# A change to a kernel

A Trainium2 kernel in Tile for eight cores. Each change is traced through the code before it is run; then its result is given, and at the end why.

## The inputs

From the reference program:

~~~python
kernel_name = 'mk_prb_d1_jaxref_r8_33c943'
~~~

The reference program's inputs, by name, type and shape, before any split over the cores:

~~~text
L0_attn_hidden_states: bfloat16 [16, 512, 128]
L0_attn_Wq: bfloat16 [128, 128]
L0_attn_bq: bfloat16 [128]
L0_attn_Wk: bfloat16 [32, 128]
L0_attn_bk: bfloat16 [32]
L0_attn_Wv: bfloat16 [32, 128]
L0_attn_bv: bfloat16 [32]
L0_attn_Wo: bfloat16 [128, 128]
L0_attn_bo: bfloat16 [128]
L0_ffn_w_gate: bfloat16 [352, 128]
L0_ffn_w_up: bfloat16 [352, 128]
L0_ffn_w_down: bfloat16 [128, 352]
~~~

## The kernel

This version passes the check below.

~~~python
import numpy as np
import ml_dtypes
import concourse.bass as bass
from concourse.libnrt import PhysicalAddress, get_dma_mask_from_physical, logical_to_physical_core_id
from concourse import mybir
DT = mybir.dt
F32, BF16, F16, U16, U32 = DT.float32, DT.bfloat16, DT.float16, DT.uint16, DT.uint32
A = mybir.AluOpType
AF = mybir.ActivationFunctionType
AX = mybir.AxisListType.X
SEQ, D, NB = 512, 128, 2
I, IB = 352, 22
EPS = 1e-5
SC = 1.0 / float(np.sqrt(8.0))
BETA = 2.0
DEN_LO = 1e-30
RAW_HI = 75.0 * float(np.sqrt(8.0))
ET = mybir.EngineType
def input_shard_spec():
    return {"L0_attn_hidden_states": (("core_a", "core_b", "hbm"), None, None)}
def _rope_table():
    inv = 1.0 / 10000.0 ** (np.arange(0, 8, 2, dtype=np.float32) / 8)
    pos = np.arange(SEQ, dtype=np.float32)
    ang = pos[:, None] * inv[None, :].astype(np.float32)
    s, c = np.sin(ang), np.cos(ang)
    t = np.concatenate([c, c, -s, s], -1).astype(np.float32)
    return np.ascontiguousarray(t.reshape(128, 4 * 16))
def kernel(tc, ins, outs):
    nc = tc.nc
    dve, act, pool, pe, sync = nc.vector, nc.scalar, nc.gpsimd, nc.tensor, nc.sync
    x_d = ins["L0_attn_hidden_states"]
    W = {k: ins["L0_attn_" + k] for k in ("Wq", "bq", "Wk", "bk", "Wv", "bv", "Wo", "bo")}
    wg_d, wu_d, wd_d = (ins["L0_ffn_w_" + k] for k in ("gate", "up", "down"))
    out_d = outs[0]
    ident_d = nc.inline_tensor(np.eye(128).astype(ml_dtypes.bfloat16), name="c_ident")
    rope_d = nc.inline_tensor(_rope_table(), name="c_rope")
    with (
        tc.tile_pool(name="const", bufs=1) as cp,
        tc.tile_pool(name="work", bufs=2) as wp,
        tc.tile_pool(name="psum", bufs=1, space=bass.MemoryType.PSUM) as pp,
    ):
        recv = cp.tile([128, 8, NB, 4, 128], BF16, name="recv")
        with tc.collective(replica_groups=[list(range(8))], shared_outs=[recv[:]], sems=3) as cc:
            if True:
                emit(tc, cc, cp, wp, pp, recv, nc, dve, act, pool, pe, sync, x_d, W, wg_d, wu_d, wd_d, out_d, ident_d, rope_d)
def emit(tc, cc, cp, wp, pp, recv, nc, dve, act, pool, pe, sync, x_d, W, wg_d, wu_d, wd_d, out_d, ident_d, rope_d):
    def side(shape, dt, name):
        return pp.tile(shape, dt, name=name, tag="side", bufs=2)
    def sring(name, shape=(128, 1024), dt=F32):
        return pp.tile(list(shape), dt, name=name, tag="S", bufs=2)
    ident = cp.tile([128, 128], BF16, name="ident")
    rope = cp.tile([128, 4, 16], F32, name="rope")
    xb = [cp.tile([128, 4, 128], BF16, name=f"xb{b}") for b in range(NB)]
    wq_sb = cp.tile([128, 128], BF16, name="wq_sb")
    wkv_sb = cp.tile([64, 128], BF16, name="wkv_sb")
    wo_sb = cp.tile([128, 128], BF16, name="wo_sb")
    b4 = cp.tile([4, 192], BF16, name="b4")
    bq4 = cp.tile([4, 128], BF16, name="bq4")
    bo1 = cp.tile([1, 128], BF16, name="bo1")
    wgu_sb = cp.tile([88, 8, 128], BF16, name="wgu_sb")
    wd_sb = cp.tile([128, I], BF16, name="wd_sb")
    def ld_x(b):
        sync.dma_start(out=xb[b][:], in_=x_d[b, :, :].rearrange("(p j) d -> p j d", j=4))
    def row4(v):
        return v[:].rearrange("(p n) -> p n", p=1).to_broadcast([4, v.shape[0]])
    warm = cp.tile([128, 1], F32, name="warm")
    dve.memset(warm[:], 0.0)
    act.activation(warm[:], warm[:], AF.Exp)
    ld_x(0)
    sync.dma_start(out=ident[:], in_=ident_d[:, :])
    sync.dma_start(out=wq_sb[:], in_=W["Wq"][:, :])
    sync.dma_start(out=wkv_sb[0:32, :], in_=W["Wk"][:, :])
    sync.dma_start(out=wkv_sb[32:64, :], in_=W["Wv"][:, :])
    sync.dma_start(out=rope[:], in_=rope_d[:, :].rearrange("p (j c) -> p j c", j=4))
    sync.dma_start(out=bq4[:], in_=row4(W["bq"]))
    sync.dma_start(out=b4[:, 128:160], in_=row4(W["bk"]))
    sync.dma_start(out=b4[:, 160:192], in_=row4(W["bv"]))
    sync.dma_start(out=wgu_sb[:, 0:4, :], in_=wg_d[:, :].rearrange("(c p) k -> p c k", p=88))
    sync.dma_start(out=wgu_sb[:, 4:8, :], in_=wu_d[:, :].rearrange("(c p) k -> p c k", p=88))
    ld_x(1)
    sync.dma_start(out=wd_sb[:], in_=wd_d[:, :])
    sync.dma_start(out=wo_sb[:], in_=W["Wo"][:, :])
    sync.dma_start(out=bo1[:], in_=W["bo"][:].rearrange("(p n) -> p n", p=1))
    mhalf = cp.tile([128, 4], F32, name="mhalf")
    cmat = cp.tile([128, 128], F32, name="cmat")
    ones = cp.tile([128, 128], BF16, name="ones")
    ones_f = cp.tile([128, 128], F32, name="ones_f")
    ident16 = cp.tile([128, 128], F16, name="ident16")
    ident4 = cp.tile([128, 128], F32, name="ident4")
    ones_pad = cp.tile([128, 56], BF16, name="ones_pad")
    q_pad = [cp.tile([128, 4, 16, 32], BF16, name=f"q_pad{b}") for b in range(NB)]
    k_pad = [cp.tile([128, 4, 2, 4, 32], BF16, name=f"k_pad{b}") for b in range(NB)]
    vpad = [cp.tile([128, 4, 4, 56], BF16, name=f"vpad{b}") for b in range(NB)]
    def zero(eng, t, pat):
        eng.memset(t.rearrange(pat).bitcast(F32), 0.0)
    pool.memset(mhalf[:], -0.5)
    zero(dve, q_pad[0][:], "p j h d -> p (j h d)")
    dve.memset(cmat[:], BETA / (8.0 * SEQ))
    zero(pool, k_pad[0][:], "p j r g d -> p (j r g d)")
    zero(pool, vpad[0][:], "p j g d -> p (j g d)")
    for r in range(2):
        pool.memset(k_pad[0][:, :, r, r::2, 8:9], 1.0)
    def late_consts():
        zero(pool, q_pad[1][:], "p j h d -> p (j h d)")
        zero(pool, k_pad[1][:], "p j r g d -> p (j r g d)")
        zero(pool, vpad[1][:], "p j g d -> p (j g d)")
        for r in range(2):
            pool.memset(k_pad[1][:, :, r, r::2, 8:9], 1.0)
    wqkvT = cp.tile([128, 192], BF16, name="wqkvT")
    def centre(w, n, nm):
        acc = cp.tile([128, 1], F32, name=f"cacc_{nm}")
        junk = wp.tile([128, 128], BF16, name="cjunk")
        act.activation(junk[0:n, :], w[:], AF.Copy, scale=-1.0 / D, accum_out=acc[0:n, :])
        act.activation(w[:], w[:], AF.Identity, bias=acc[0:n, :])
    woT = cp.tile([128, 128], BF16, name="woT")
    def prep_wo():
        ps = side([128, 128], BF16, "wops")
        wop = wp.tile([128, 128], BF16, name="wop")
        dve.tensor_copy(
            wop[:].rearrange("p (r a c) -> p a r c", r=2, a=2), wo_sb[:].rearrange("p (a r c) -> p a r c", r=2, a=2)
        )
        pe.transpose(ps[:], wop[:], ident[:])
        dve.tensor_copy(woT[:], ps[:])
    brow4 = cp.tile([4, 4, 192], BF16, name="brow4")
    def prep_bias():
        act.copy(
            b4[:, 0:128].rearrange("p (h g d) -> p g h d", g=4, h=4), bq4[:].rearrange("p (g h d) -> p g h d", g=4, h=4)
        )
        for j in range(4):
            act.activation(brow4[:, j, :], b4[:], AF.Copy, scale=ident4[0:4, j : j + 1])
    wguT = cp.tile([128, 2, 352], F16, name="wguT")
    wdT = cp.tile([128, 3, 128], BF16, name="wdT")
    def grid_v(a, shape, nm):
        v = wp.tile(shape, F32, name=f"v_{nm}", tag="wv", bufs=3)
        dve.tensor_scalar(v[:].bitcast(U32), a.bitcast(U32), 0x7F800000, 0x00400000, A.bitwise_and, A.bitwise_or)
        dve.tensor_scalar(v[:], v[:], 1.5, float(2**22), A.max, A.mult)
        return v
    def grid_q(a, v):
        pool.tensor_tensor(a, a, v[:], A.add)
        pool.tensor_tensor(a, a, v[:], A.subtract)
    def wscale(src, shape_b, nm, mulfin):
        bm = wp.tile(shape_b, F32, name=f"bm_{nm}", tag="wbm")
        dve.tensor_reduce(bm[:], src, AX, A.max, apply_absolute_value=True)
        s = wp.tile(shape_b, F32, name=f"s_{nm}", tag="wsc")
        dve.tensor_scalar(s[:], bm[:], 1.0 / 6.0, 1e-12, A.mult, A.max)
        r = wp.tile(shape_b, F32, name=f"r_{nm}", tag="wr")
        dve.reciprocal(r[:], s[:])
        dve.tensor_scalar(r[:], r[:], 1.0 - 2.0**-21, None, A.mult)
        if mulfin != 1.0:
            dve.tensor_scalar(s[:], s[:], mulfin, None, A.mult)
        return s, r
    wq16, wst = {}, {}
    def w_scale(w):
        if w == "d":
            src, n, nb = wd_sb[:].rearrange("p (b i) -> p b i", i=16), 128, IB
        else:
            src, n, nb = wgu_sb[:, 4 * w : 4 * w + 4, :].rearrange("p c (b i) -> p (c b) i", i=16), 88, 32
        s, r = wscale(src, [n, nb], f"w{w}", 0.5 if w == "d" else 1.0)
        a = wp.tile([n, nb, 16], F32, name="wa", tag="wa", bufs=3)
        pool.tensor_tensor(a[:], src, r[:].unsqueeze(2).to_broadcast([n, nb, 16]), A.mult)
        wst[w] = (a, s, n, nb)
    def w_v(w):
        a, s, n, nb = wst[w]
        v = grid_v(a[:], [n, nb, 16], f"w{w}")
        grid_q(a[:], v)
        if w == "d":
            wq = wp.tile([128, 352], BF16, name="wdq", tag="wdq")
            o = wq[:].rearrange("p (i b) -> p b i", b=IB)
        else:
            wq = wp.tile([88, 4, 128], F16, name="wq16", tag="wq16")
            o = wq[:].rearrange("p c (b i) -> p (c b) i", i=16)
        pool.tensor_tensor(o, a[:], s[:].unsqueeze(2).to_broadcast([n, nb, 16]), A.mult)
        wq16[w] = wq
    def w_tr(w):
        ps = side([128, 352], F16, "wgps")
        for c in range(4):
            pe.transpose(ps[:, 88 * c : 88 * c + 88], wq16[w][:, c, :], ident16[0:88, 0:88])
        dve.tensor_copy(wguT[:, w, :].rearrange("p (i b) -> p i b", b=IB), ps[:].rearrange("p (b i) -> p i b", i=16))
    def wd_tr():
        ps = side([128, 3, 128], BF16, "wdps")
        for c, n in enumerate((128, 128, 96)):
            pe.transpose(ps[0:n, c, :], wq16["d"][:, 128 * c : 128 * c + n], ident[:])
        dve.tensor_copy(wdT[:, 0:2, :], ps[:, 0:2, :])
        dve.tensor_copy(wdT[0:96, 2, :], ps[0:96, 2, :])
    st = [dict() for _ in range(NB)]
    now = [0]
    def front(b, fast):
        S = st[b]
        xps = side([128, 512], BF16, "xps")
        for j in range(4):
            pe.transpose(xps[:, 128 * j : 128 * j + 128], xb[b][:, j, :], ident[:])
        stats = wp.tile([128, 4, 6], F32, name="stats")
        mv = cp.tile([128, 4, 2], F32, name=f"mv{b}")
        for j in range(4):
            dve.bn_stats(stats[:, j, :], xb[b][:, j, :])
        for j in range(4):
            dve.bn_aggr(mv[:, j, :], stats[:, j, :])
        ve = wp.tile([128, 4], F32, name="ve")
        dve.tensor_scalar(ve[:], mv[:, :, 1], EPS, None, A.add)
        rstd = cp.tile([128, 4], F32, name=f"rstd{b}")
        pool.tensor_tensor(rstd[:], ve[:], mhalf[:], A.pow)
        sd = wp.tile([128, 4], BF16, name="sd")
        pool.tensor_tensor(sd[:], ve[:], rstd[:], A.mult)
        rp = wp.tile([128, 4, 16], F32, name="rp")
        pool.tensor_tensor(rp[:], rope[:], rstd[:].unsqueeze(2).to_broadcast([128, 4, 16]), A.mult)
        S.update(mv=mv, rstd=rstd)
        if fast:
            dve.tensor_copy(ident4[:], ident[:])
            centre(wq_sb, 128, "q")
        xT = wp.tile([128, 512], BF16, name="xT")
        (act.copy if fast else dve.tensor_copy)(xT[:], xps[:])
        if fast:
            centre(wkv_sb, 64, "kv")
            ps = side([128, 192], BF16, "wps")
            pe.transpose(ps[:, 0:128], wq_sb[:], ident[:])
            pe.transpose(ps[:, 128:192], wkv_sb[:], ident[0:64, 0:64])
            act.copy(
                wqkvT[:, 0:128].rearrange("p (h g d) -> p g h d", g=4, h=4),
                ps[:, 0:128].rearrange("p (g h d) -> p g h d", g=4, h=4),
            )
            act.copy(wqkvT[:, 128:192], ps[:, 128:192])
            prep_bias()
            xcentre(b)
            xq_a(b)
            pool.tensor_copy(ident16[:], ident[:])
            late_consts()
        yield
        yield
        yield
        yield
        sps = side([4, 128], BF16, "sps4")
        pe.transpose(sps[:], sd[:], ident[:])
        sdT = wp.tile([4, 128], BF16, name="sdT")
        (act.copy if fast else dve.tensor_copy)(sdT[:], sps[:])
        yield
        yield
        if fast:
            t = sring("qkvps", (128, 4, 256))
            parts = [(t, 0, 4)]
        else:
            parts = [(None, 0, 2), (None, 2, 2)]
        t1 = wp.tile([128, 4, 20, 8], BF16, name="t1")
        t2 = wp.tile([128, 4, 20, 8], BF16, name="t2")
        for t, j0, nj in parts:
            if t is None:
                t = side([128, 2, 256], F32, "qkvps1")
            for j in range(nj):
                pe.matmul(
                    t[:, j, 0:192], xT[:, 128 * (j0 + j) : 128 * (j0 + j) + 128], wqkvT[:], start=(j % 2 == 0),
                    stop=False, skip_group_check=True,
                )
            for j in range(nj):
                pe.matmul(
                    t[:, j, 0:192], sdT[:], brow4[:, j0 + j, :], start=False, stop=(j % 2 == 1), skip_group_check=True
                )
            js = slice(j0, j0 + nj)
            qk = t[:, :, 0:160].rearrange("p j (h d) -> p j h d", d=8)
            for lo, hi in ((16, 20), (0, 16)) if fast else ((0, 20),):
                n = hi - lo
                dve.tensor_tensor(
                    t1[:, js, lo:hi, :], qk[:, :, lo:hi, :], rp[:, js, 0:8].unsqueeze(2).to_broadcast([128, nj, n, 8]),
                    A.mult,
                )
                for o in range(2):
                    dve.tensor_tensor(
                        t2[:, js, lo:hi, 4 * o : 4 * o + 4], qk[:, :, lo:hi, 1 - o :: 2],
                        rp[:, js, 8 + 4 * o : 12 + 4 * o].unsqueeze(2).to_broadcast([128, nj, n, 4]), A.mult,
                    )
                if fast and lo:
                    k_add(b, t1, t2, dve)
            if fast:
                for j in range(4):
                    act.activation(
                        vpad[b][:, j, :, 24:32], t[:, j, 160:192].rearrange("p (g d) -> p g d", d=8), AF.Copy,
                        scale=rstd[:, j : j + 1],
                    )
            else:
                dve.tensor_tensor(
                    vpad[b][:, js, :, 24:32], t[:, :, 160:192].rearrange("p j (g d) -> p j g d", d=8),
                    rstd[:, js].unsqueeze(2).unsqueeze(2).to_broadcast([128, nj, 4, 8]), A.mult,
                )
            yield
            yield
            yield
        if not fast:
            k_add(b, t1, t2, dve)
        dve.tensor_tensor(q_pad[b][:, :, :, 0:8], t1[:, :, 0:16, :], t2[:, :, 0:16, :], A.add)
        yield
        yield
        yield
        ss = wp.tile([128, 4, 20], F32, name="ss")
        kps = side([128, 4], F32, "kps")
        kr = wp.tile([128, 4], F32, name="kr")
        for r in range(2):
            dve.tensor_reduce(
                ss[:, :, 16 + r : 20 : 2], k_pad[b][:, :, r, r::2, 0:8], AX, A.add, apply_absolute_value=True
            )
        for j in range(4):
            pe.matmul(kps[:], cmat[:], ss[:, j, 16:20], start=(j == 0), stop=(j == 3))
        kT = cp.tile([128, 2, 512], BF16, name=f"kT{b}")
        qT = cp.tile([128, 4, 512], BF16, name=f"qT{b}")
        for r in range(2):
            kq = side([128, 512], BF16, "kTps")
            for j in range(4):
                pe.transpose(kq[:, 128 * j : 128 * j + 128], k_pad[b][:, j, r, :, :], ident[:])
            (act.copy if fast else dve.tensor_copy)(kT[:, r, :], kq[:])
            yield
        dve.tensor_reduce(ss[:, :, 0:16], q_pad[b][:, :, :, 0:8], AX, A.add, apply_absolute_value=True)
        dve.tensor_scalar(kr[:], kps[:], -1.0, None, A.mult)
        dve.tensor_tensor(
            q_pad[b][:, :, :, 8].rearrange("p j (h g) -> p j h g", g=4),
            ss[:, :, 0:16].rearrange("p j (h g) -> p j h g", g=4),
            kr[:].unsqueeze(1).unsqueeze(1).to_broadcast([128, 4, 4, 4]),
            A.mult,
        )
        S.update(kT=kT, qT=qT)
        yield
        yield
        yield
        for h in range(4):
            q_tr(b, h, act.copy if fast and h % 2 else dve.tensor_copy)
            yield
            yield
    def k_add(b, t1, t2, eng):
        for r in range(2):
            eng.tensor_tensor(
                k_pad[b][:, :, r, r::2, 0:8], t1[:, :, 16 + r : 20 : 2, :], t2[:, :, 16 + r : 20 : 2, :], A.add
            )
    def q_tr(b, h, cpy):
        qT = st[b]["qT"]
        ps = side([128, 512], BF16, "qTps")
        for j in range(4):
            pe.transpose(
                ps[:, 128 * j : 128 * j + 128], q_pad[b][:, j, 4 * h : 4 * h + 4, :], ident[:]
            )
        cpy(qT[:, h, :], ps[:])
    def mk_units(b):
        u = [(0, (h,), 0, 512) for h in range(4)]
        if b == 0:
            return u + [(j, (h,), 0, 512) for j in range(1, 4) for h in range(4)]
        for lo in (0, 256):
            u += [(j, (2 * hp, 2 * hp + 1), lo, 256) for j in range(1, 4) for hp in range(2)]
        return u
    units = [mk_units(b) for b in range(NB)]
    NSPEC = 7
    def s_mm(b, n, g, o):
        S = st[b]
        j, hs, lo, w = units[b][n]
        p0 = 64 * (g // 2)
        r = S["qT"][p0 : p0 + 64, hs[0] : hs[0] + len(hs), lo : lo + w]
        pe.matmul(
            o, S["kT"][p0 : p0 + 64, g % 2, 128 * j : 128 * j + 128], r, start=True, stop=True, tile_position=(p0, 0)
        )
    def pv(b, n, g, P):
        j, hs, lo, w = units[b][n]
        half, gg = g % 2, g // 2
        bank = st[b]["XY"][half]
        nq, dq = (gg, 2 + gg) if half == 0 else (2 + gg, gg)
        last = n == len(units[b]) - 1
        for i, h in enumerate(hs):
            o = 24 - 8 * h
            for pos, wgt in ((nq, vpad[b][:, j, g, o : o + 32]), (dq, ones_pad[:, o : o + 32])):
                pe.matmul(
                    bank[32 * pos : 32 * pos + 32, lo : lo + w], wgt, P[:, i * w : i * w + w], start=(n == 0), stop=last,
                    skip_group_check=True, tile_position=(0, 32 * pos),
                )
    halves = [(b, n, half) for b in range(NB) for n in range(len(units[b])) for half in range(2)]
    def attention():
        pend = []
        def flush(k):
            for _ in range(min(k, len(pend))):
                b, n, half, P = pend.pop(0)
                if n == 0 and half == 0:
                    st[b]["XY"] = [pp.tile([128, 512], F32, name=f"{nm}{b}", tag=nm) for nm in "XY"]
                for gg in range(2):
                    pv(b, n, 2 * gg + half, P[:, 512 * gg : 512 * gg + 512])
        def s_half(k):
            b, n, half = halves[k]
            t = sring("sps")
            for gg in range(2):
                s_mm(b, n, 2 * gg + half, t[:, 512 * gg : 512 * gg + 512])
            return t
        cur = s_half(0)
        for k, (b, n, half) in enumerate(halves):
            P = wp.tile([128, 1024], BF16, name="P", tag="P", bufs=10)
            act.activation(P[:], cur[:], AF.Exp, scale=SC)
            pend.append((b, n, half, P))
            nxt = s_half(k + 1) if k + 1 < len(halves) else None
            while pend[0][0] != b:
                flush(1)
            late = b == 1 and n < 3
            if late:
                if len(pend) > 6:
                    flush(1)
            else:
                flush(max(0, min(2, len(pend) - 1)))
            cur = nxt
            if n == NSPEC - 1 and half == 1:
                flush(len(pend))
                repair(b, k + 1, cur)
            yield k
        flush(len(pend))
        yield len(halves)
    def check_high(b):
        S = st[b]
        sq = wp.tile([128, 4, 20, 8], BF16, name="sq")
        for r in range(2):
            kk = k_pad[b][:, :, r, r::2, 0:8]
            pool.tensor_tensor(sq[:, :, 16 + r : 20 : 2, :], kk, kk, A.mult)
        pool.tensor_tensor(sq[:, :, 0:16, :], q_pad[b][:, :, :, 0:8], q_pad[b][:, :, :, 0:8], A.mult)
        yield
        s2 = wp.tile([128, 4, 20], F32, name="s2")
        dve.tensor_reduce(s2[:], sq[:], AX, A.add)
        km = wp.tile([128, 4], F32, name="km")
        dve.tensor_reduce(km[:], s2[:, :, 16:20].rearrange("p j g -> p g j"), AX, A.max)
        yield
        ps = side([128, 128], F32, "kmps")
        pe.transpose(ps[0:4, :], km[:], ident4[:])
        kx = wp.tile([4, 4], F32, name="kx")
        dve.tensor_reduce(kx[:, 0:1], ps[0:4, :], AX, A.max)
        dve.tensor_scalar(kx[:], ident4[0:4, 0:4], kx[:, 0:1], None, A.mult)
        yield
        ps2 = side([128, 4], F32, "kmps2")
        pe.matmul(ps2[:], ones_f[0:4, :], kx[:], start=True, stop=True)
        k2 = wp.tile([128, 4], F32, name="k2")
        dve.tensor_scalar(k2[:], ps2[:], 1.02, None, A.mult)
        u2 = wp.tile([128, 4, 16], F32, name="u2")
        dve.tensor_tensor(
            u2[:].rearrange("p j (h g) -> p j h g", g=4),
            s2[:, :, 0:16].rearrange("p j (h g) -> p j h g", g=4),
            k2[:].unsqueeze(1).unsqueeze(1).to_broadcast([128, 4, 4, 4]),
            A.mult,
        )
        c2 = wp.tile([128, 4, 16], F32, name="c2")
        dve.tensor_scalar(c2[:], q_pad[b][:, :, :, 8], -1.0, RAW_HI, A.mult, A.add)
        dve.tensor_tensor(c2[:], c2[:], c2[:], A.mult)
        dve.tensor_tensor(u2[:], u2[:], c2[:], A.is_gt)
        fl = cp.tile([128, 2], F32, name=f"fl{b}")
        dve.tensor_reduce(fl[:, 0:1], u2[:].rearrange("p j h -> p (j h)"), AX, A.max)
        S["fl"] = fl
        yield
    def check_low(b):
        S = st[b]
        mn = wp.tile([128, 1], F32, name="mn")
        dve.tensor_reduce(mn[64:128, :], S["XY"][0][64:128, :], AX, A.min)
        dve.tensor_reduce(mn[0:64, :], S["XY"][1][0:64, :], AX, A.min)
        dve.tensor_scalar(S["fl"][:, 1:2], mn[:], DEN_LO, None, A.is_lt)
    def check_flag(b):
        S = st[b]
        ps = side([1, 2], F32, "flps")
        pe.matmul(ps[:], ones_f[:, 0:1], S["fl"][:], start=True, stop=True)
        m = wp.tile([1, 1], F32, name="flm")
        dve.tensor_reduce(m[:], ps[:], AX, A.max)
        fi = cp.tile([1, 1], DT.int32, name=f"fi{b}")
        dve.tensor_scalar(fi[:], m[:], 1.0, None, A.min)
        S["fi"] = fi
    def repair(b, k, cur):
        S = st[b]
        r = nc.values_load(S["fi"][0:1, 0:1], engines=(ET.PE, ET.Activation, ET.DVE), min_val=0, max_val=1)
        with tc.If(r != 0):
            mx = wp.tile([128, 4, 16], F32, name="mx", bufs=1)
            for j in range(4):
                for h in range(4):
                    for g in range(4):
                        ps = side([128, 512], F32, "mxps")
                        pe.matmul(
                            ps[:], S["qT"][32 * g : 32 * g + 8, h, 128 * j : 128 * j + 128],
                            S["kT"][32 * g : 32 * g + 8, g % 2, :], start=True, stop=True, tile_position=(32 * g, 0),
                        )
                        dve.tensor_reduce(mx[:, j, 4 * h + g : 4 * h + g + 1], ps[:], AX, A.max)
            dve.tensor_scalar(q_pad[b][:, :, :, 8], mx[:], -1.0, None, A.mult)
            for h in range(4):
                q_tr(b, h, dve.tensor_copy)
            for n in range(NSPEC):
                for g in range(4):
                    ps = side([128, 512], F32, "redo")
                    s_mm(b, n, g, ps[:])
                    P = wp.tile([128, 512], BF16, name="Pr")
                    act.activation(P[:], ps[:], AF.Exp, scale=SC)
                    pv(b, n, g, P[:])
            bb, n, half = halves[k]
            for gg in range(2):
                s_mm(bb, n, 2 * gg + half, cur[:, 512 * gg : 512 * gg + 512])
    def evacuate(b, lo, w):
        S = st[b]
        X, Y = S["XY"]
        sl = slice(lo, lo + w)
        den = wp.tile([128, w], F32, name="den", tag=f"den{w}")
        num = wp.tile([128, w], F32, name="num", tag=f"num{w}")
        dve.tensor_copy(den[0:64, :], X[64:128, sl])
        dve.tensor_copy(num[0:64, :], X[0:64, sl])
        dve.tensor_copy(den[64:128, :], Y[0:64, sl])
        dve.tensor_copy(num[64:128, :], Y[64:128, sl])
        return den, num
    def ctx(b, lo, w, dn, eng):
        S = st[b]
        den, num = dn
        cT = wp.tile([128, w], BF16, name="cT", tag=f"cT{w}")
        for o in range(0, w, 128):
            dve.reciprocal(den[:, o : o + 128], den[:, o : o + 128])
            eng.tensor_tensor(cT[:, o : o + 128], num[:, o : o + 128], den[:, o : o + 128], A.mult)
        S[f"cT{lo}"] = cT
    def grid16(a, shape, nm):
        v = wp.tile(shape, F16, name=f"v16_{nm}", tag=f"v16_{nm}")
        dve.tensor_scalar(v[:].bitcast(U16), a.bitcast(U16), 0x7C00, 0x0200, A.bitwise_and, A.bitwise_or)
        dve.tensor_scalar(v[:], v[:], 1.5, 512.0, A.max, A.mult)
        t = wp.tile(shape, F16, name=f"t16_{nm}", tag=f"t16_{nm}")
        dve.tensor_tensor(t[:], a, v[:], A.add)
        dve.tensor_tensor(t[:], t[:], v[:], A.subtract)
        return t
    def xcentre(b):
        S = st[b]
        xc = wp.tile([128, 4, 128], F32, name="xc")
        for j in range(4):
            dve.tensor_scalar(xc[:, j, :], xb[b][:, j, :], S["mv"][:, j, 0:1], None, A.subtract)
        x4 = xc[:].rearrange("p j (b i) -> p j b i", i=16)
        bm = wp.tile([128, 4, 8], F32, name="xbm")
        dve.tensor_reduce(bm[:], x4, AX, A.max, apply_absolute_value=True)
        S.update(x4=x4, bm=bm)
    def xq_a(b):
        S = st[b]
        rstd, x4, bm = S["rstd"], S["x4"], S["bm"]
        rb = rstd[:].unsqueeze(2).to_broadcast([128, 4, 8])
        s = wp.tile([128, 4, 8], F32, name="xs")
        pool.tensor_tensor(s[:], bm[:], rb, A.mult)
        dve.tensor_scalar(s[:], s[:], 1.0 / 6.0, 1e-12, A.mult, A.max)
        r = wp.tile([128, 4, 8], F32, name="xr")
        dve.reciprocal(r[:], s[:])
        pool.tensor_tensor(r[:], r[:], rb, A.mult)
        a = wp.tile([128, 4, 8, 16], F32, name="xa")
        pool.tensor_tensor(a[:], x4, r[:].unsqueeze(3).to_broadcast([128, 4, 8, 16]), A.mult)
        S.update(xa=a, xs=s)
    def xq_v(b):
        S = st[b]
        a, s = S["xa"], S["xs"]
        v = grid_v(a[:], [128, 4, 8, 16], "x")
        grid_q(a[:], v)
        xq = wp.tile([128, 4, 8, 16], F16, name="xq")
        pool.tensor_tensor(xq[:], a[:], s[:].unsqueeze(3).to_broadcast([128, 4, 8, 16]), A.mult)
        S["xq"] = xq
    def xq_tr(b):
        S = st[b]
        ps = side([128, 512], F16, "xqps")
        for j in range(4):
            pe.transpose(ps[:, 128 * j : 128 * j + 128], S["xq"][:, j, :, :].rearrange("p b i -> p (b i)"), ident16[:])
        xqT = wp.tile([128, 512], F16, name="xqT")
        dve.tensor_copy(xqT[:], ps[:])
        S["xqT"] = xqT
    def gate_up(b, j):
        S = st[b]
        if j == 0:
            S["h2"] = wp.tile([128, 4, 352], F32, name="h2")
        if now[0] in (12, 44):
            yield
        gp = side([128, 352], F32, "gps")
        xT = S["xqT"][:, 128 * j : 128 * j + 128]
        pe.matmul(gp[:], xT, wguT[:, 0, :], start=True, stop=True)
        yield
        th = wp.tile([128, 352], F32, name="th")
        act.activation(th[:], gp[:], AF.Tanh, scale=0.5)
        up = side([128, 352], F32, "ups")
        pe.matmul(up[:], xT, wguT[:, 1, :], start=True, stop=True)
        dve.scalar_tensor_tensor(th[:], th[:], 1.0, gp[:], A.add, A.mult)
        dve.tensor_tensor(S["h2"][:, j, :], th[:], up[:], A.mult)
        yield
    def h_scale(b, j0, nj):
        S = st[b]
        h2 = S["h2"][:, j0 : j0 + nj, :]
        if j0 == 0:
            S["hq"] = wp.tile([128, 4, 352], BF16, name="hq")
        bm = wp.tile([128, nj, IB], F32, name="hbm")
        dve.tensor_reduce(bm[:], h2.rearrange("p j (i b) -> p j b i", b=IB), AX, A.max, apply_absolute_value=True)
        s = wp.tile([128, nj, IB], F32, name="hs")
        dve.tensor_scalar(s[:], bm[:], 1.0 / 6.0, 2e-12, A.mult, A.max)
        r = wp.tile([128, nj, IB], F32, name="hr")
        dve.reciprocal(r[:], s[:])
        a = wp.tile([128, nj, 352], F16, name="ha")
        pool.tensor_tensor(
            a[:].rearrange("p j (i b) -> p j i b", b=IB),
            h2.rearrange("p j (i b) -> p j i b", b=IB),
            r[:].unsqueeze(2).to_broadcast([128, nj, 16, IB]),
            A.mult,
        )
        sb = wp.tile([128, nj, IB], BF16, name="hsb")
        dve.tensor_copy(sb[:], s[:])
        S[f"ha{j0}"] = (a, sb)
    def h_v(b, j0, nj):
        S = st[b]
        a, sb = S[f"ha{j0}"]
        q = grid16(a[:], [128, nj, 352], "h")
        pool.tensor_tensor(
            S["hq"][:, j0 : j0 + nj, :].rearrange("p j (i b) -> p j i b", b=IB),
            q[:].rearrange("p j (i b) -> p j i b", b=IB),
            sb[:].unsqueeze(2).to_broadcast([128, nj, 16, IB]),
            A.mult,
        )
    def hq_tr(b, c):
        S = st[b]
        if c == 0:
            S["hqT"] = wp.tile([128, 3, 512], BF16, name="hqT")
        n = (128, 128, 96)[c]
        ps = side([128, 512], BF16, "hqps")
        for j in range(4):
            pe.transpose(ps[0:n, 128 * j : 128 * j + 128], S["hq"][:, j, 128 * c : 128 * c + n], ident[:])
        dve.tensor_copy(S["hqT"][0:n, c, :], ps[0:n, :])
    out_sb = [cp.tile([128, 4, 128], BF16, name=f"out_sb{b}") for b in range(NB)]
    def final_base(b, js):
        S = st[b]
        ps = side([128, 4, 128], F32, "fps")
        for j in js:
            mm = lambda l, r, s=False: pe.matmul(ps[:, j, :], l, r, start=s, stop=False, skip_group_check=True)
            mm(ident[:], xb[b][:, j, :], j == js[0])
            mm(ones[0:1, :], bo1[:])
            for c, n in enumerate((128, 128, 96)):
                mm(S["hqT"][0:n, c, 128 * j : 128 * j + 128], wdT[0:n, c, :])
        return ps
    def final_wo(b, js, ps, cpy):
        cT = st[b][f"cT{128 * js[0]}"]
        for i, j in enumerate(js):
            pe.matmul(
                ps[:, j, :], cT[:, 128 * i : 128 * i + 128], woT[:], start=False, stop=(j == js[-1]), skip_group_check=True
            )
        cpy(out_sb[b][:, js[0] : js[-1] + 1, :], ps[:, js[0] : js[-1] + 1, :])
    def send(b, js, sem):
        jl, jh = js[0], js[-1] + 1
        for arm in tc.SwitchCoreId([ET.Pool], n=256):
            rank = arm.logical % 8
            dst = logical_to_physical_core_id(arm.logical - rank, arm.node_id_4)
            to = PhysicalAddress.from_phys(dst, node_id=arm.node_id_4)
            mask = get_dma_mask_from_physical(arm.pa.phys, dst)
            cc.remote_dma(
                recv[:, rank, b, jl:jh, :], out_sb[b][:, jl:jh, :], remote_sem=cc.sems[sem], pid=to.pnc,
                routing_id=to.rid, dma_engine_mask=mask,
            )
            if rank == 0:
                total = 0
                for r in range(8):
                    src = logical_to_physical_core_id(arm.logical + r, arm.node_id_4)
                    total += bin(get_dma_mask_from_physical(src, dst)).count("1")
                cc.wait_inc(cc.sems[sem], total, acquire=[recv[:, :, b, jl:jh, :]])
    pid = sync.partition_id()
    def store(b, js):
        jl, jh = js[0], js[-1] + 1
        dst = out_d[:, :, :].rearrange("(r b) (p j) d -> b p r j d", b=NB, j=4)[b]
        with tc.If(pid == 0):
            for r in (0, 4):
                sync.dma_start(
                    out=dst[:, r : r + 4, jl:jh, :].rearrange("p r j d -> p r (j d)"),
                    in_=recv[:, r : r + 4, b, jl:jh, :].rearrange("p r j d -> p r (j d)"),
                )
    def chain_ffn():
        xq_v(0)
        w_scale(0)
        yield 1
        w_scale(1)
        yield 4
        w_v(0)
        xq_tr(0)
        yield 2
        w_v(1)
        yield 5
        w_tr(0)
        yield 5
        w_tr(1)
        yield 1
        for j in range(4):
            yield from gate_up(0, j)
            if j == 1:
                h_scale(0, 0, 2)
        h_v(0, 0, 2)
        h_scale(0, 2, 2)
        yield 1
        xcentre(1)
        yield 2
        h_v(0, 2, 2)
        xq_a(1)
        yield 3
        xq_v(1)
        w_scale("d")
        for c in range(3):
            yield 1
            hq_tr(0, c)
        yield 1
        w_v("d")
        xq_tr(1)
        yield 2
        for j in range(4):
            yield from gate_up(1, j)
            if j == 1:
                h_scale(1, 0, 2)
                wd_tr()
        h_v(1, 0, 2)
        h_scale(1, 2, 2)
        yield 3
        h_v(1, 2, 2)
    def chain_b():
        yield
        yield from check_high(0)
        yield from front(1, False)
        prep_wo()
        yield
        yield from check_high(1)
    def steps(gen):
        for v in gen:
            for _ in range(v or 1):
                yield
    with tc.manual_schedule():
        for _ in front(0, True):
            pass
    tc.no_sync_barrier()
    dve.memset(ones_f[:], 1.0)
    dve.memset(ones[:], 1.0)
    dve.memset(ones_pad[:], 0.0)
    dve.memset(ones_pad[:, 24:32], 1.0)
    with tc.manual_schedule(engines={ET.PE, ET.Activation}):
        chains = [steps(chain_b()), steps(chain_ffn())]
        A_js, B_js = [0, 1], [2, 3]
        dn = {}
        for k in attention():
            if k in (9, 41):
                check_low(k // 32)
            if k in (11, 43):
                check_flag(k // 32)
            if k == 33:
                dn[0] = evacuate(0, 0, 512)
            if k == 36:
                ctx(0, 0, 512, dn[0], pool)
            if k == 46:
                fin0 = final_base(0, range(4))
            if k == 47:
                final_wo(0, range(4), fin0, dve.tensor_copy)
                send(0, range(4), 0)
                store(0, range(4))
            if k == 54:
                dn[1] = evacuate(1, 0, 256)
                ctx(1, 0, 256, dn[1], dve)
            if k in (51, 53, 55):
                hq_tr(1, (k - 51) // 2)
            if k == 57:
                finA = final_base(1, A_js)
            if k == 59:
                final_wo(1, A_js, finA, dve.tensor_copy)
                send(1, A_js, 1)
                store(1, A_js)
            if k == 61:
                finB = final_base(1, B_js)
            now[0] = k
            for c in chains:
                next(c, None)
        for c in chains:
            for _ in c:
                pass
        dn[2] = evacuate(1, 256, 256)
        ctx(1, 256, 256, dn[2], dve)
        final_wo(1, B_js, finB, act.copy)
        send(1, B_js, 2)
        store(1, B_js)
~~~

## The check

Each version is built for the chip and then run in the instruction-level simulator with its race detector on. The run must end, and the outputs must be finite and agree with the reference within bounds. A version can fail by a data race, a semaphore race, a deadlock, NaN or inf, wrong values, a read of memory that it has not written, or a refusal by the build. The simulator fills memory that was never written with NaN and refuses most reads of bytes that still belong to an earlier tile. Tile gives a tile its slot at its first write; tiles of one tag take their slots in the order in which the code first writes them, while other ready work may be reordered; a deadlock over slots is found when the kernel is built.

## Change 1, to the kernel above

~~~diff
--- before.py
+++ after.py
@@ -297,6 +297,10 @@
             )
         for j in range(4):
             pe.matmul(kps[:], cmat[:], ss[:, j, 16:20], start=(j == 0), stop=(j == 3))
+        if not fast:
+            dve.tensor_scalar(kr[:], kps[:], -1.0, None, A.mult)
+            dve.tensor_reduce(ss[:, :, 0:16], q_pad[b][:, :, :, 0:8], AX, A.add, apply_absolute_value=True)
+            yield
         kT = cp.tile([128, 2, 512], BF16, name=f"kT{b}")
         qT = cp.tile([128, 4, 512], BF16, name=f"qT{b}")
         for r in range(2):
@@ -305,8 +309,10 @@
                 pe.transpose(kq[:, 128 * j : 128 * j + 128], k_pad[b][:, j, r, :, :], ident[:])
             (act.copy if fast else dve.tensor_copy)(kT[:, r, :], kq[:])
             yield
-        dve.tensor_reduce(ss[:, :, 0:16], q_pad[b][:, :, :, 0:8], AX, A.add, apply_absolute_value=True)
-        dve.tensor_scalar(kr[:], kps[:], -1.0, None, A.mult)
+            yield
+        if fast:
+            dve.tensor_reduce(ss[:, :, 0:16], q_pad[b][:, :, :, 0:8], AX, A.add, apply_absolute_value=True)
+            dve.tensor_scalar(kr[:], kps[:], -1.0, None, A.mult)
         dve.tensor_tensor(
             q_pad[b][:, :, :, 8].rearrange("p j (h g) -> p j h g", g=4),
             ss[:, :, 0:16].rearrange("p j (h g) -> p j h g", g=4),
@@ -409,16 +415,20 @@
             pool.tensor_tensor(sq[:, :, 16 + r : 20 : 2, :], kk, kk, A.mult)
         pool.tensor_tensor(sq[:, :, 0:16, :], q_pad[b][:, :, :, 0:8], q_pad[b][:, :, :, 0:8], A.mult)
         yield
+        yield
+        yield
         s2 = wp.tile([128, 4, 20], F32, name="s2")
         dve.tensor_reduce(s2[:], sq[:], AX, A.add)
         km = wp.tile([128, 4], F32, name="km")
         dve.tensor_reduce(km[:], s2[:, :, 16:20].rearrange("p j g -> p g j"), AX, A.max)
+        yield
         yield
         ps = side([128, 128], F32, "kmps")
         pe.transpose(ps[0:4, :], km[:], ident4[:])
         kx = wp.tile([4, 4], F32, name="kx")
         dve.tensor_reduce(kx[:, 0:1], ps[0:4, :], AX, A.max)
         dve.tensor_scalar(kx[:], ident4[0:4, 0:4], kx[:, 0:1], None, A.mult)
+        yield
         yield
         ps2 = side([128, 4], F32, "kmps2")
         pe.matmul(ps2[:], ones_f[0:4, :], kx[:], start=True, stop=True)
@@ -522,11 +532,11 @@
         rstd, x4, bm = S["rstd"], S["x4"], S["bm"]
         rb = rstd[:].unsqueeze(2).to_broadcast([128, 4, 8])
         s = wp.tile([128, 4, 8], F32, name="xs")
-        pool.tensor_tensor(s[:], bm[:], rb, A.mult)
+        dve.tensor_tensor(s[:], bm[:], rb, A.mult)
         dve.tensor_scalar(s[:], s[:], 1.0 / 6.0, 1e-12, A.mult, A.max)
         r = wp.tile([128, 4, 8], F32, name="xr")
         dve.reciprocal(r[:], s[:])
-        pool.tensor_tensor(r[:], r[:], rb, A.mult)
+        dve.tensor_tensor(r[:], r[:], rb, A.mult)
         a = wp.tile([128, 4, 8, 16], F32, name="xa")
         pool.tensor_tensor(a[:], x4, r[:].unsqueeze(3).to_broadcast([128, 4, 8, 16]), A.mult)
         S.update(xa=a, xs=s)
@@ -694,12 +704,10 @@
         yield 3
         h_v(1, 2, 2)
     def chain_b():
-        yield
-        yield from check_high(0)
+        yield 3
         yield from front(1, False)
+        yield
         prep_wo()
-        yield
-        yield from check_high(1)
     def steps(gen):
         for v in gen:
             for _ in range(v or 1):
@@ -712,8 +720,8 @@
     dve.memset(ones[:], 1.0)
     dve.memset(ones_pad[:], 0.0)
     dve.memset(ones_pad[:, 24:32], 1.0)
-    with tc.manual_schedule(engines={ET.PE, ET.Activation}):
-        chains = [steps(chain_b()), steps(chain_ffn())]
+    with tc.manual_schedule(engines={ET.PE, ET.Activation, ET.DVE, ET.Pool}):
+        chains = [steps(check_high(0)), steps(chain_b()), steps(chain_ffn())]
         A_js, B_js = [0, 1], [2, 3]
         dn = {}
         for k in attention():
@@ -721,6 +729,8 @@
                 check_low(k // 32)
             if k in (11, 43):
                 check_flag(k // 32)
+            if k == 31:
+                chains.append(steps(check_high(1)))
             if k == 33:
                 dn[0] = evacuate(0, 0, 512)
             if k == 36:
~~~

### Trace

1. The diff, in order.
- `front`: for `not fast`, `kr` and the q part of `ss` are computed right after the `kps` matmuls, then a `yield`. The fast path keeps the old place. The `kT` loop gains a `yield`.
- `check_high`: four more yields. Touches no shape, only the timing of `s2`, `km`, `kmps`, `kx`, `kmps2`, `k2`, `u2`, `c2`, `fl`.
- `xq_a`: two products move from `pool` to `dve`; `xs`, `xr`.
- `chain_b`: loses both `check_high` calls, gains `yield 3` and a `yield` before `prep_wo`.
- `manual_schedule` now also fixes DVE and Pool order.
- `check_high(0)` is its own chain from the start; `check_high(1)` is appended at k == 31.

2. `front`, fast case. `for _ in front(0, True)` exhausts the generator, so extra yields emit nothing. `kr` and `ss[:, :, 0:16]` keep their place before the column-8 product. Both branches define `kr` once.

3. `front`, slow case. `kr` reads `kps` after four matmuls with `start=(j == 0), stop=(j == 3)`, so the group is complete. The reduce reads `q_pad[1][:, :, :, 0:8]`, written by the `A.add` before the preceding yields. It writes `ss` columns 0:16, while the matmuls read 16:20. `kps` is therefore dead before either `kTps` is written, which leaves the "side" ring (2 slots) lighter.

4. Chain_b by hand; its call at k comes after attention's body for k. `yield 3` uses k = 0, 1, 2. `front(1)` starts at 3 (`xps`); `sps4` at 7; `qkvps1` at 9 and 12; `k_add` and the q add at 15; `kps` and `kr` at 18; `kTps` at 19 and 21; column 8 and `S.update(kT=kT, qT=qT)` at 23; `q_tr` at 26, 28, 30, 32; `prep_wo` at 35.

5. Does attention ask for `st[1]["qT"]` before it is written? Batch 0 has 16 units, so k = 0..31. `nxt = s_half(k + 1)` for half 32 is emitted in the body of 31: h = 0, written at 26. Half 34 (h = 1) is emitted at 33, written at 28. Half 36 (h = 2) at 35, written at 30. Half 38 (h = 3) at 37, written at 32, five iterations earlier. Later units use heads already present. `woT` at 35 precedes `final_wo` at 47.

6. `check_high(0)`: `sq` at k = 0, `s2` and `km` at 3, `kmps` at 5, `kmps2` and `S["fl"] = fl` at 7. `check_low(0)` writes `S["fl"][:, 1:2]` at 9 and `check_flag(0)` runs at 11, so both columns exist. `repair(0, ...)` comes in the body of 13, after `fi`.

7. `check_high(1)`: appended in the handler of 31, before the chain loop. `sq` at 31 reads columns 0:8 from step 15; `km` at 34; `kmps` at 36; `kmps2`, `c2` and `fl` at 38. `c2` reads column 8, written at 23. `check_low(1)` is at 41, `check_flag(1)` at 43, repair at 45. There is no missing key and no early read.

8. Could the fixed DVE and Pool order close a cycle through the "side" slots? The ffn chain's yields are unchanged: `xqps` at 5, `w_tr` at 12 and 17, batch 0 `gps` at 18, 20, 22, 24 with `ups` one later; `hq_tr` 33 to 35; `xqps` at 36; batch 1 `gps` at 38, 40, 42; a skip at 44; `gps` at 45 and `ups` at 46.
- k = 19 and 21: `gps` is held and `kTps` takes the other slot; its DVE copy to `kT` stands before `ups` in code. DVE reaches it without needing `ups`.
- k = 38: `gps` is held, then `kmps2`; `k2` reads it in the same step, before `ups` at 39.
- k = 43: `gps` from 42 is held, `flps` is read at once by `flm`.
- k = 46: `gps`, `fps` and `ups` make three. `ups` must wait for `gps` to be released. Its last reader is `dve.scalar_tensor_tensor(th[:], th[:], 1.0, gp[:], ...)`, which needs only `th` and `gp` and stands in DVE order before the read of `up`. So PE waits for DVE and DVE does not wait for PE there.
- `finA` (57 to 59) and `finB` (61 to the end): the ffn chain's last step is at 50 and `hq_tr(1, ...)` ends at 55, so no third tile appears.
- Repairs at 13 and 45: no `gps` is open, since batch 1's fourth begins only after 44's skip.

9. SBUF tags with 2 slots. `xs`, `xa`, `sq`, `t1`, `ss`, `h2`, `hq`, `xq` have two tiles each. `wsc` has three: w0's scale is last read in `w_v(0)` at 5, and "d" is first written at 32. `ha` has four, but `h_v(0, 0, 2)` stands before `h_scale(0, 2, 2)` and so on in pairs. `th`, `v16_h` and `t16_h` are consumed in the step that writes them or before the next pair. No first write stands before the last use of the tile two back on a fixed engine.

10. X and Y, one slot each. For b = 1 flushing is held: k = 32..37 gather six entries and `len(pend) > 6` is false; at 38 n = 3 and the first `pv(1, 0, ...)` is written. `evacuate(0, 0, 512)` is emitted at 33, so its DVE reads precede and depend only on earlier matmuls.

11. Pool order around `send`. On rank 0 the `wait_inc` now stands ahead of `h_v(1, 0, 2)`'s Pool product at 47. Can a peer depend on rank 0 first? Peers only send into `recv` and have no `wait_inc`, and rank 0's own `remote_dma` precedes its wait. The wait ends, at a cost in time only. Whether the builder takes a switch block within a Pool-ordered region is not shown in the printed lines; the `tc.If` on PE, ACT and DVE already stands in a region ordered on PE and ACT.

12. `xq_a` on DVE: `bm`, `rb`, `s` and `r` are SBUF fp32 [128, 4, 8], all starting at partition 0, so the start-quadrant hang in the Trainium skill's Vector engine page does not arise. `rb` is a stride-0 read. `r` in place uses the same elements. Pool's product with `r` is a tracked dependency; values stay fp32.

13. DVE's `check_low(0)` read of X at 9 shares a bank with later `pv` writes. The Trainium skill's PSUM page makes such an overlap a collision; it is a tracked same-bank pair of two engines and so gets ordered. Same-engine DVE chains are likewise given their waits.

14. Weighing: no read moves ahead of its writer, no slot cycle was found, and the arithmetic is unchanged. The riskiest new access is `c2` at 38 reading `q_pad[1][:, :, :, 8]`, closed by the column-8 product at 23; for slots it is `ups` at 46, closed by the `scalar_tensor_tensor` that stands before the read of `up`. The forecast is a pass, with the remaining doubt on a deadlock from the four fixed orders.

Verdict before the run: it passes the check (chance of passing: 82 in 100).

### Result

The version passed the check.

## Why change 1 passed

A near version deadlocked:

~~~text
concourse.bass_interp.DeadlockException: Deadlock detected!
Tile kTps_1092 (needed by I-1093, InstMatmult from kernel.py::305) is waiting for a slot of tag 'side' of pool 'psum' (bufs=2); all of that tag's slots are held by gps_1081, kps_1065.
If the tiles on a line above must be live at the same time, raise bufs= for their tag or give some of them another tag.
Core 0, ins I-1094, InstMatmult from kernel.py::305 deadlocked waiting for instruction I-1093, InstMatmult from kernel.py::305 to start in instruction I-1094
Core 0, ins I-1095, InstMatmult from kernel.py::305 deadlocked waiting for instruction I-1094, InstMatmult from kernel.py::305 to start in instruction I-1095
[cut]
~~~

From that version to this one (the hunks that bear on the fault; 4 others are left out):

~~~diff
--- before.py
+++ after.py
@@ -298,4 +298,8 @@
         for j in range(4):
             pe.matmul(kps[:], cmat[:], ss[:, j, 16:20], start=(j == 0), stop=(j == 3))
+        if not fast:
+            dve.tensor_scalar(kr[:], kps[:], -1.0, None, A.mult)
+            dve.tensor_reduce(ss[:, :, 0:16], q_pad[b][:, :, :, 0:8], AX, A.add, apply_absolute_value=True)
+            yield
         kT = cp.tile([128, 2, 512], BF16, name=f"kT{b}")
         qT = cp.tile([128, 4, 512], BF16, name=f"qT{b}")
@@ -306,6 +310,8 @@
             (act.copy if fast else dve.tensor_copy)(kT[:, r, :], kq[:])
             yield
-        dve.tensor_reduce(ss[:, :, 0:16], q_pad[b][:, :, :, 0:8], AX, A.add, apply_absolute_value=True)
-        dve.tensor_scalar(kr[:], kps[:], -1.0, None, A.mult)
+            yield
+        if fast:
+            dve.tensor_reduce(ss[:, :, 0:16], q_pad[b][:, :, :, 0:8], AX, A.add, apply_absolute_value=True)
+            dve.tensor_scalar(kr[:], kps[:], -1.0, None, A.mult)
         dve.tensor_tensor(
             q_pad[b][:, :, :, 8].rearrange("p j (h g) -> p j h g", g=4),
@@ -695,10 +705,8 @@
         h_v(1, 2, 2)
     def chain_b():
-        yield
-        yield from check_high(0)
+        yield 3
         yield from front(1, False)
+        yield
         prep_wo()
-        yield
-        yield from check_high(1)
     def steps(gen):
         for v in gen:
@@ -713,6 +721,6 @@
     dve.memset(ones_pad[:], 0.0)
     dve.memset(ones_pad[:, 24:32], 1.0)
-    with tc.manual_schedule():
-        chains = [steps(chain_b()), steps(chain_ffn())]
+    with tc.manual_schedule(engines={ET.PE, ET.Activation, ET.DVE, ET.Pool}):
+        chains = [steps(check_high(0)), steps(chain_b()), steps(chain_ffn())]
         A_js, B_js = [0, 1], [2, 3]
         dn = {}
~~~

The place most likely to break is the two-slot "side" ring while `kps` is live in `front(1, False)`.

In the near version `kps` and the first `kTps` come at k = 20. `gps` is then written at k = 20, and the second `kTps` at k = 21. Its transposes need a slot while `gps` and `kps` hold both, which fits the message: "held by gps_1081, kps_1065".

The readers that would free them, the `kr` line and `dve.scalar_tensor_tensor(th[:], ...)`, both stand after the second `kT` copy in code. With DVE held to code order, that copy waits for the transposes, so the cycle closes. That bare `tc.manual_schedule()` holds DVE is inferred, but likely from the message.

The version that passed puts `dve.tensor_scalar(kr[:], kps[:], -1.0, None, A.mult)` directly after the `kps` matmuls at k = 18. `kps` is free before `kTps` at 19 and 21, where only one `gps` is held. DVE order is still fixed here, so moving the reader is what matters.

The first kernel also had `kr` after the loop. There `engines={ET.PE, ET.Activation}` left DVE free to run it early. In `front(0, True)` the late `kr` is harmless because no `gps` is live.

The rule, tiles of one tag sharing `bufs` slots, comes from the code and the message.

On a chip. No chip run of this version is shown, and a pass in the simulator leaves that open.

The trace in hindsight. The forecast was right. Step 3 decided it: `kps` is "dead before either `kTps` is written". Step 8 confirms that one `gps` plus one `kTps` fit at 19 and 21. The recounted schedule in steps 4 to 8 holds.

Step 11 is false in "The wait ends, at a cost in time only": `cc.wait_inc` by default executes nothing and holds no engine. Later accesses to the acquired `recv` bytes, here in `store`, wait for the count. The Pool product at k = 47 is not held by it.

Step 11 also left open whether a switch block is accepted in a Pool-ordered region; the pass settles that. The deadlock doubt of step 14 is settled for this build. Step 14 ranked `ups` at 46 as the slot risk; the near run shows `kps` was one.

To carry over. When an engine is newly held to code order, check for a small ring that, where earlier tiles hold all its slots, the last reader of one of them on that engine stands before any instruction of that engine that waits for a later tile of the same ring.
